# A change to a kernel

A Trainium2 kernel in raw Bass. Each change is traced through the code before it is run; then its result is given, and at the end why.

## The inputs

From the reference program:

~~~python
kernel_name = 'mk_seq_postln_d1_jaxref_r4_a90ee1'
~~~

The reference program's inputs, by name, type and shape:

~~~text
L0_attn_x: float32 [1, 4096, 512]
L0_attn_Wq: float32 [2048, 512]
L0_attn_Wk: float32 [512, 512]
L0_attn_Wv: float32 [512, 512]
L0_attn_Wo: float32 [512, 2048]
L0_ffn_SU_ug: float32 [512]
L0_ffn_SU_dp: float32 [2048]
L0_ffn_Wscale_ug: float32 [4096]
L0_ffn_Wscale_dp: float32 [512]
L0_ffn_W_up: float32 [2048, 512]
L0_ffn_W_gate: float32 [2048, 512]
L0_ffn_W_down: float32 [512, 2048]
~~~

## The kernel

This version passes the check below. Parts that the changes do not touch are left out, as marked.

~~~python
from contextlib import ExitStack
import numpy as np
import concourse.bass as bass
from concourse import mybir
F32 = mybir.dt.float32
F32R = mybir.dt.float32r
ALU = mybir.AluOpType
ACT = mybir.ActivationFunctionType
AX_X = mybir.AxisListType.X
P = 128
T = 4096
D = 512
DC = D // P
H, KV, HD = 16, 4, 128
G = H // KV
MT = 512
NM = T // MT
CH = 128
NCH = MT // CH
F = 2048
FB = F // P
EPS = 1e-5
BASE = 1152
ZEROINGS = 18
def f32(ap):
    return ap.bitcast(F32)
ORDER_PE = """
J21 U03 C11 C12 Z10 J22 J23 J24 Z11 U10 C13 U11 D1 J30 Z12 J31 C20 U12 Z13 C21 T2 U13 J32 J33 Z20 J34 Z21 C22
U20 U21 C23 D2 Z22 U22 J00' Z23 T3 U23 C30 J01' Z30 C31 C32 J02' J03' U30 J04' Z31 U31 V0' Z32 J10' Z33 C33 V1'
C00' T0' C01' U32 U33 D3 J11' J12' Z00' U00' J13' Z01' J14' U01' V2' V3' C02' C03' Z02' J20' D0' Z03' T1' U02'
C10'
"""
ORDER_ACT = """
O02 A10 X20 S21 O03 L20 A11 N11 X21 L21 S22 S23 X22 S24 L22 X23 N12 A12 O10 L23 X24 A13 O11 L24 S30 N13 S31 X30
A20 N20 O12 K2 X31 A21 O13 L30 L31 S32 S33 N21 X32 H0' S34 H1' A22 N22 H2' O20 X33 L32 H3' A23 X34 L33 N23 O21
O22 L34 S00' K3 N30 O23 A30 X00' S01' A31 N31 L00' X01' S02' L01' S03' A32 X02' O30 L02' S04' X03' N32 O31 L03'
W0' N33 X04' L04' S10' A33 W1' X10' K0' A00' N00' O32 A01' O33 L10' S11' S12' X11' N01' O00' L11' S13' X12' N02'
L12' S14' X13' O01' L13' W2' X14' L14' W3' A02' A03' N03' S20' K1' N10'
"""
ORDER_DVE = """
N10 R20 A10 P12 E20 P13 M21 P14 R21 N11 A11 E21 Q2 M22 R22 M23 E22 R23 M24 E23 R24 N12 A12 P21 E24 A13 Y1 P22
M30 N13 P23 R30 P24 M31 A20 R31 E30 K2 E31 N20 A21 Q3 M32 R32 M33 N21 E32 R33 H0' M34 H1' A22 N22 H2' R34 E33 Y2
H3' A23 E34 N23 P31 P32 P33 M00' K3 N30 P34 R00' A30 E00' Q0' M01' A31 R01' N31 E01' M02' R02' M03' A32 E02'
R03' M04' E03' N32 R04' W0' N33 E04' M10' A33 R10' W1' E10' K0' A00' N00' A01' P01' Y3 P02' P03' M11' P04' R11'
Q1' E11' N01' M12' R12' M13' E12' N02' R13' M14' E13' R14' W2' E14' W3' A02' A03' N03' Y0' P11' K1' M20'
"""
ORDER_POOL = """
G10 I21 L20 G11 L21 I22 I23 I24 L22 L23 G12 L24 I30 G13 I31 G20 L30 G21 I32 L31 I33 I34 G22 L32 L33 G23 L34 I00'
G30 I01' L00' G31 I02' L01' I03' G32 L02' I04' L03' L04' I10' G33 G00' L10' G01' I11' I12' L11' I13' L12' I14'
L13' L14' G02' G03' I20'
"""
ORDER_SP = """
O02 O03 O10 O11 Y1 O12 O13 B3' B1' S0' O20 B2' Y2 B0' O21 O22 O23 O30 O31 O32 O33 Y3 O00' O01' Y0'
"""
def events_in(order):
    return [(w[0], int(w[1]), int((w[2:].rstrip("'")) or 0), int(w[-1] == "'")) for w in order.split()]
EVENTS = {"PE": events_in(ORDER_PE), "ACT": events_in(ORDER_ACT), "DVE": events_in(ORDER_DVE),
          "POOL": events_in(ORDER_POOL), "SP": events_in(ORDER_SP)}
START_PE = """
J00 J01 V0 V1 J02 V2 J03 V3 J04 J10 J11 T0 J12 C00 J13 C01 Z00 J14 U00 C02 Z01 J20 U01 C03 Z02 U02 Z03 D0 T1 C10
"""
START_ACT = """
w00 H0 H1 H2 H3 w01 w02 w03 w04 w05 S00 S01 w06 X00 W0 X01 L00 w07 W1 L01 w08 S02 w09 W2 X02 w10 L02 S03 w11 W3 X03
w12 L03 S04 w13 S10 X04 w14 L04 S11 X10 K0 N00 L10 S12 X11 A00 L11 S13 X12 A01 N01 w15 L12 X13 S14 O00 L13 A02 N02
w16 X14 L14 S20 O01 A03 N03 K1 N10
"""
START_DVE = """
w00 H0 H1 H2 H3 w01 w02 w03 w04 w05 M00 R00 M01 w06 R01 E00 W0 E01 w07 W1 Q0 w08 M02 R02 W2 E02 P01 M03 w10 R03
W3 E03 P02 M04 P03 R04 w12 M10 E04 R10 P04 M11 E10 K0 N00 w13 R11 M12 E11 A00 R12 M13 w14 E12 A01 N01 R13 Q1 E13 M14
A02 N02 R14 w15 E14 w16 A03 N03 Y0 P11 K1 M20
"""
START_POOL = """
I00 I01 L00 L01 I02 w09 L02 I03 w11 L03 I04 I10 L04 I11 L10 I12 G00 L11 I13 G01 L12 I14 L13 G02 L14 I20 G03
"""
START_SP = """
B3 B1 S0 B2 B0 O00 O01 Y0
"""
def start_events(order):
    return [(kind, a, b, 1) for kind, a, b, _ in events_in(order)]
START = {"PE": start_events(START_PE), "ACT": start_events(START_ACT), "DVE": start_events(START_DVE),
         "POOL": start_events(START_POOL), "SP": start_events(START_SP)}
def first_tile(order, pieces):
    for piece, before in pieces:
        order = order.replace(before, piece + " " + before, 1)
    return events_in(order)
FIRST_TILE = {"ACT": first_tile(ORDER_ACT, (("w17", "O02"), ("w18", "X20"), ("w19", "L20"), ("w20", "S22"), ("w21", "X23"), ("w22", "L23"), ("w23", "O11"))),
              "DVE": first_tile(ORDER_DVE, (("w17", "N10"), ("w18", "P12"), ("w19", "E21"), ("w20", "M23"), ("w21", "A12"), ("w22", "Y1"), ("w23", "P23"))),
              "POOL": first_tile(ORDER_POOL, ())}
POOL_PIECES = (9, 11)
NU = KV * NCH
NR = KV * (G + 1)
NT = G + 1
XS = 3
NW = H + KV + DC
NB = 3
JOBS = [e for e in EVENTS["PE"] if e[0] in "JVTD"]
def job_bank(kind, a, b=0):
    return [e[:3] for e in JOBS].index((kind, a, b)) % NB
START_JOBS = [e[:3] for e in START["PE"] if e[0] in "JVTD"]
START_ROUND = (job_bank("D", 0), job_bank("T", 1), job_bank("J", 2, 0), NB, NB + 1)
START_BANK = {job: START_ROUND[i % (NB + 2)] for i, job in enumerate(START_JOBS[:12])}
START_BANK.update({("T", 0, 0): START_ROUND[2], ("J", 1, 2): START_ROUND[1], ("J", 1, 3): NB + 1, ("J", 1, 4): START_ROUND[0]})
START_BANK.update({job: job_bank(*job) for job in START_JOBS[-3:]})
def bank_index(kind, a, b, where):
    return START_BANK[kind, a, b] if where == "start" else job_bank(kind, a, b)
def start_job_before(bank, before):
    found = [job for job in START_JOBS[:before] if START_BANK[job] == bank]
    return [found[-1] + (1, 0)] if found else []
def jobs_before(kind, a, b, d, where):
    if where == "start":
        return start_job_before(START_BANK[kind, a, b], START_JOBS.index((kind, a, b)))
    bank = job_bank(kind, a, b)
    order = [e + (body,) for body in (-1, 0) for e in JOBS if job_bank(*e[:3]) == bank]
    back = order[:order.index((kind, a, b, d, 0))][::-1]
    found = []
    for e in back:
        if where == "end":
            if e[4] == -1 or e[3] == 0:
                return found + [e]
        else:
            found.append(e)
            if e[4] == 0 or e[3] == 1:
                return found
    return found
LAST_PE = """
J21 U03 C11 C12 Z10 J22 J23 J24 Z11 U10 C13 U11 D1 J30 Z12 J31 C20 U12 Z13 C21 T2 U13 J32 J33 Z20 J34 Z21 C22
U20 U21 C23 D2 Z22 U22 Z23 T3 U23 C30 Z30 C31 C32 U30 Z31 U31 Z32 C33 U32 Z33 U33 D3
"""
LAST_DVE = """
N10 R20 A10 P12 E20 P13 M21 P14 R21 N11 A11 E21 Q2 M22 R22 M23 E22 R23 M24 E23 R24 N12 A12 P21 E24 A13 Y1 P22
M30 N13 P23 R30 P24 M31 A20 R31 E30 K2 E31 N20 A21 Q3 M32 R32 M33 N21 E32 R33 M34 A22 N22 R34 E33 Y2
A23 E34 N23 K3 N30 A30 A31 N31 P31 P32 A32 N32 N33 A33 P33 P34 Y3
"""
LAST_POOL = """
G10 I21 L20 G11 L21 I22 I23 I24 L22 L23 G12 L24 I30 G13 I31 G20 L30 G21 I32 L31 I33 I34 G22 L32 G23 L33 L34
G30 G31 G32 G33
"""
LAST_TILE = {"PE": events_in(LAST_PE), "DVE": events_in(LAST_DVE), "POOL": events_in(LAST_POOL)}
W_PARTS = ("g0", "g1", "u1", "S1", "S2", "S3", "S4")
X_PARTS = ("a0", "a1", "T2", "T1", "T3", "T4", "b1")
PRODUCTS = ("g0", "g1", "S2", "S1", "S3", "u1", "S4")
NP = len(PRODUCTS)
TWO = 2 * MT
NS2 = T // TWO
def phases(nc, xT, wq, wk, wv, cosT, sinT, x, wo, su, consts, wd, sd, wsd, wg, wu, wsg, wsu, num_d, den_d, rden_d, x1_d, x2_d, wd_d, out):
    ctx = ExitStack()
    NC = T // CH
    WP = 8
    QC = D // NM
    KB = DC // 2
    XR, HS, WDS = 2, 3, 3
    ZL = 5
    KZ = NS2 * 2 * FB - ZL
    with ctx:
        def sem(name):
            return ctx.enter_context(nc.semaphore(name))
        def at(kb, name, shape, dt=F32):
            return nc.alloc_sbuf_tensor_at(name, shape, dt, offset=int(BASE + 1024 * kb))
        wqh, wql = at(0, "wqh", [P, H, DC, HD], F32R), at(32, "wql", [P, H, DC, HD], F32R)
        wvh, wvl = at(88, "wvh", [P, DC, KV * HD], F32R), at(104, "wvl", [P, DC, KV * HD], F32R)
        wkh, wkl = at(96, "wkh", [P, KV, DC, HD], F32R), at(112, "wkl", [P, KV, DC, HD], F32R)
        rq, rk, rv = at(32, "rq", [P, H, DC, HD]), at(112, "rk", [P, KV, DC, HD]), at(104, "rv", [P, DC, KV * HD])
        xah, xal = at(124, "xah", [P, DC, MT], F32R), at(140, "xal", [P, DC, MT], F32R)
        Vh, Vl = at(132, "Vh", [P, NCH, KV * HD], F32R), at(148, "Vl", [P, NCH, KV * HD], F32R)
        Qh = [at(160 + 10 * i, f"Qh{i}", [P, G + 1, MT], F32R) for i in range(2)]
        Ql = [at(180 + 10 * i, f"Ql{i}", [P, G + 1, MT], F32R) for i in range(2)]
        tb = [at(64 + 2 * i, f"tb{i}", [P, MT]) for i in range(NT)]
        pr = [at(74 + 2 * i, f"pr{i}", [P, MT]) for i in range(G)]
        xst = at(82, "xst", [P, XS, MT])
        no = [at(120 + 2 * i, f"no{i}", [P, G, CH]) for i in range(2)]
        Kth, Ktl = at(156, "Kth", [P, NCH, HD], F32R), at(158, "Ktl", [P, NCH, HD], F32R)
        Ah = [at(200 + 2 * i, f"Ah{i}", [P, G, CH], F32R) for i in range(2)]
        Al = [at(204 + 2 * i, f"Al{i}", [P, G, CH], F32R) for i in range(2)]
        Kf, zc, dn = at(210, "Kf", [P, MT]), at(212, "zc", [P, MT]), at(214, "dn", [P, MT])
        cosb, sinb = at(216, "cosb", [P, MT]), at(218, "sinb", [P, MT])
        Sh = [at(220 + i / 2, f"Sh{i}", [P, HD], F32R) for i in range(2)]
        Sl = [at(221 + i / 2, f"Sl{i}", [P, HD], F32R) for i in range(2)]
        woh, wol = at(0, "woh", [P, H, D], F32R), at(32, "wol", [P, H, D], F32R)
        wor = at(32, "wor", [P, H, D])
        fa, fb = at(64, "fa", [P, FB, QC]), at(68, "fb", [P, FB, QC])
        fh, fl = at(72, "fh", [P, FB, QC], F32R), at(76, "fl", [P, FB, QC], F32R)
        fo = at(80, "fo", [P, FB, QC])
        scb = at(84, "scb", [P, D])
        da0, da = at(209.5, "da0", [P, NCH * H * CH // P]), at(86, "da", [P - P // NM, T * H // P])
        nt = [at(88 + 8 * i, f"nt{i}", [P, H, CH]) for i in range(2)]
        rb = [at(104 + 8 * i, f"rb{i}", [P, H * CH]) for i in range(2)]
        xr = [at(120 + 2 * i, f"xr{i}", [P, D]) for i in range(2)]
        oh = [at(124 + 8 * i, f"oh{i}", [P, H, CH], F32R) for i in range(2)]
        ol = [at(140 + 8 * i, f"ol{i}", [P, H, CH], F32R) for i in range(2)]
        x1 = [at(156 + 2 * i, f"x1{i}", [P, D]) for i in range(2)]
        xs, xb, xc = at(160, "xs", [P, DC, MT]), at(168, "xb", [P, DC, MT]), at(176, "xc", [P, DC, MT])
        xsh, xsl = at(184, "xsh", [P, DC, MT], F32R), at(192, "xsl", [P, DC, MT], F32R)
        x2 = at(200, "x2", [P, DC, MT])
        identb, had, hadr = at(208, "identb", [P, P]), at(208.5, "had", [P, P]), at(209, "hadr", [P, P], F32R)
        x_at = dict(zip(X_PARTS, ((124, 128), (140, 144), (22, 26), (30, 34), (38, 42), (46, 50), (54, 58))))
        xh = [at(x_at[n][0], f"xch{i}", [P, KB, MT], F32R) for i, n in enumerate(X_PARTS)]
        xl = [at(x_at[n][1], f"xcl{i}", [P, KB, MT], F32R) for i, n in enumerate(X_PARTS)]
        xq = at(104, "xcr", [P, 2, DC, MT])
        xt = [at(k, f"xct{i}", [P, KB, MT]) for i, k in enumerate((210, 214, 218, 176))]
        wh = [at(k, f"wch{i}", [P, NP, KB, P], F32R) for i, k in enumerate((96, 4))]
        wl = [at(k, f"wcl{i}", [P, NP, KB, P], F32R) for i, k in enumerate((64, 11))]
        wr = [at(k, f"wcr{i}", [P, 2, DC, P]) for i, k in enumerate((88, 84))]
        ws = at(92, "wcs", [P, 4, KB, P])
        wdr = [at(k, f"wdr{i}", [P, D]) for i, k in enumerate((0, 2, 154))]
        wdh, wdl = [at(72 + 4 * i, f"wdh{i}", [P, D], F32R) for i in range(2)], [at(74 + 4 * i, f"wdl{i}", [P, D], F32R) for i in range(2)]
        hb = [at(200 + 2 * f if f < 4 else 18 + 2 * (f - 4) if f < 6 else 180 + 2 * (f - 6), f"hb{f}", [P, MT])
              for f in range(FB)]
        p1, u2, u3 = at(62, "p1", [P, MT]), at(132, "u2", [P, MT]), at(134, "u3", [P, MT])
        ga, gb, ub = at(136, "ga", [P, MT]), at(148, "gb", [P, MT]), at(150, "ub", [P, MT])
        tha, thb = at(138, "tha", [P, MT]), at(152, "thb", [P, MT])
        hh = [at(k, f"hh{i}", [P, MT], F32R) for i, k in enumerate((120, 156, 80))]
        hl = [at(k + 2, f"hl{i}", [P, MT], F32R) for i, k in enumerate((120, 156, 80))]
        wdz = [at(22 + 2 * i, f"wdz{i}", [P, D], F32R) for i in range(2 * ZL)]
        hz = [at(22 + 4 * ZL + 2 * i, f"hz{i}", [P, MT], F32R) for i in range(2 * ZL)]
        x1r = [at(160 + 8 * i, f"x1r{i}", [P, NCH, D]) for i in range(2)]
        small = iter(range(0, 768, 32))
        def little(name, n):
            first = [next(small) for _ in range(-(-n // 8))][0]
            return at(222 + first / 1024, name, [P, n])
        minus1, carry, onesd = little("minus1", 1), little("carry", KV), little("onesd", P // G)
        neghalf, suc, sdc = little("neghalf", 1), little("suc", DC), little("sdc", FB)
        stats, mv, ve, rstd = little("stats", 6), little("mv", 2), little("ve", 1), little("rstd", 1)
        sg, su2 = little("sg", FB), little("su2", FB)
        cstats, cmv, cve, crstd = little("statsc", 6), little("mvc", 2), little("vec", 1), little("rstdc", 1)
        pj = [ctx.enter_context(nc.psum_tensor(f"pj{i}", [P, MT], F32)) for i in range(NB)]
        psc = [ctx.enter_context(nc.psum_tensor(f"psc{i}", [P, G * CH], F32)) for i in range(2)]
        pnum = [ctx.enter_context(nc.psum_tensor(f"pnum{i}", [P, G * CH], F32)) for i in range(2)]
        pst = ctx.enter_context(nc.psum_tensor("pst", [P, KV * HD], F32))
        jobs_at = pj + pnum
        free = sorted(range(NB), key=lambda i: max(k for k, e in enumerate(JOBS) if not e[3] and job_bank(*e[:3]) == i))
        banks = [pj[free[0]], psc[0], psc[1], pj[free[1]], pj[free[2]], pnum[0], pnum[1], pst]
        py, pt, ph = [banks[0], banks[3]], [banks[i][:, :].rearrange("p (c t) -> p c t", c=DC) for i in (2, 1)], banks[4:]
        banks = [banks[:4], banks[4:]]
        x_v = x.rearrange("(n p) d -> n p d", p=CH)
        x1_v = x1_d.rearrange("(n p) d -> n p d", p=CH)
        out_v = out.rearrange("(n p) d -> n p d", p=CH)
        wa_in = [sem(f"wa_in{i}") for i in range(NW)]
        c_in, wa_hi, wa_lo, wa_lo_pool, zeroed = sem("c_in"), sem("wa_hi"), sem("wa_lo"), sem("wa_lo_pool"), sem("zeroed")
        xst_in = [sem(f"xst_in{i}") for i in range(DC)]
        xa_hi, xa_lo = sem("xa_hi"), sem("xa_lo")
        s_hi, s_lo = sem("s_hi"), sem("s_lo")
        cs_in = sem("cs_in")
        passed = sem("passed")
        j_done, v_done, t_done, dn_done = sem("j_done"), sem("v_done"), sem("t_done"), sem("dn_done")
        shifted, cos_done, sin_done, rot_done = sem("shifted"), sem("cos_done"), sem("sin_done"), sem("rot_done")
        exp_done, f_done, hi_done = sem("exp_done"), sem("f_done"), sem("hi_done")
        lo_done = sem("lo_done")
        v_hi, v_lo, t_hi, t_lo = sem("v_hi"), sem("v_lo"), sem("t_hi"), sem("t_lo")
        state_zero = sem("state_zero")
        z_scan, z_carry, z_product = sem("z_scan"), sem("z_carry"), sem("z_product")
        sc_done, a_hi, a_ready = sem("sc_done"), sem("a_hi"), sem("a_ready")
        sc_free = sem("sc_free")
        state_done = sem("state_done")
        num_free = sem("num_free")
        den_free = sem("den_free")
        unit_done = sem("unit_done")
        num_out = [sem("num_out0"), sem("num_out1")]
        den_out = sem("den_out")
        wo_in = [sem("wo_in0"), sem("wo_in1")]
        mat_in, had_ready = sem("mat_in"), sem("had_ready")
        wo_hi, wo_lo = sem("wo_hi"), sem("wo_lo")
        d_in, d_step, d_out = sem("d_in"), sem("d_step"), sem("d_out")
        nt_in = [sem("nt_in0"), sem("nt_in1")]
        rb_in = [sem("rb_in0"), sem("rb_in1")]
        xr_in = [sem("xr_in0"), sem("xr_in1")]
        o_done, o_hi, o_lo = sem("o_done"), sem("o_hi"), sem("o_lo")
        y_done = sem("y_done")
        r_done = sem("r_done")
        ln_step, rstd_done, x1_ready = sem("ln_step"), sem("rstd_done"), sem("x1_ready")
        x1_out = [sem("x1_out0"), sem("x1_out1")]
        tr_done = sem("tr_done")
        tr_free = sem("tr_free")
        bf_step, xs_hi = sem("bf_step"), sem("xs_hi")
        xs_lo = sem("xs_lo")
        had_done = sem("had_done")
        had_free = sem("had_free")
        x2_out = sem("x2_out")
        f_in, sc_in, sd_ready = sem("f_in"), sem("sc_in"), sem("sd_ready")
        f_step, f_hi, f_lo, f_mm, f_w, f_out = sem("f_step"), sem("f_hi"), sem("f_lo"), sem("f_mm"), sem("f_w"), sem("f_out")
        w_in, wd_in = [sem(f"wc_in{i}") for i in range(XR)], [sem(f"wd_in{i}") for i in range(WDS)]
        w_hi, w_lo, w_sum = sem("wc_hi"), sem("wc_lo"), sem("wc_sum")
        csc_in, sc_step = sem("scale_in"), sem("scale_step")
        xq_in = [sem(f"xcr_in{i}") for i in range(4)]
        x_sum, x_hi, x_lo = sem("xc_sum"), sem("xc_hi"), sem("xc_lo")
        product_done = sem("product_done")
        chain_out = sem("chain_out")
        sum_done = sem("sum_done")
        tanh_done, silu_done = sem("tanh_done"), sem("silu_done")
        ha_done, hb_done = sem("ha_done"), sem("hb_done")
        h_hi, h_lo, wd_hi, wd_lo = sem("h_hi"), sem("h_lo"), sem("wd_hi"), sem("wd_lo")
        d_done, yb_done, y_free = sem("down_done"), sem("yb_done"), sem("y_free")
        lnc_step, rc_done, o_ready = sem("lnc_step"), sem("rc_done"), sem("o_ready")
        x1_in = [sem(f"x1_in{i}") for i in range(2)]
        o_out = [sem(f"o_out{i}") for i in range(2)]
        def heads(a, i):
            return a[:, i * (H // WP):(i + 1) * (H // WP)].rearrange("p h n -> p (h n)")
        def flat(a):
            return a.rearrange("p c t -> p (c t)")
        def wide(a):
            return a.rearrange("p a c t -> p (a c t)")
        def raw_w(n, name):
            k = int(name[1])
            return flat(wr[n % XR][:, "gu".index(name[0]), k * KB:(k + 1) * KB])
        def raw_x(name):
            k = int(name[1])
            return flat(xq[:, "ab".index(name[0]), k * KB:(k + 1) * KB])
        def sum_w(k):
            return flat(ws[:, k - 1])
        def sum_x(k):
            return flat(xt[k - 1])
        def x_source(i):
            return sum_x(int(X_PARTS[i][1])) if X_PARTS[i][0] == "T" else raw_x(X_PARTS[i])
        W_PIECES = ((0, 2), (2, 3), (3, 7))
        def w_source(n, i):
            return (wr[n % XR][:, 0].rearrange("p c t -> p (c t)"), raw_w(n, "u1"), wide(ws[:]))[i]
        def gate_up_banks(m, f):
            g = banks[m % 2]
            return g[f % 2], g[2], g[3]
        def result_banks(k):
            m, half = k // (2 * FB), k // FB % 2
            return banks[m % 2 if half else 1 - m % 2]
        def down_parts(k):
            if k < KZ:
                return wdh[k % 2], wdl[k % 2], hh[k % HS], hl[k % HS]
            return wdz[k - KZ], wdz[k - KZ + ZL], hz[k - KZ], hz[k - KZ + ZL]
        def wait_used(eng, k, back):
            if k >= KZ:
                eng.wait_ge(product_done, NS2 * FB * NP)
                return
            k -= back
            if k >= 0:
                if k % FB == FB - 1:
                    eng.wait_ge(yb_done, (k // FB + 1) * NCH)
                else:
                    eng.wait_ge(d_done, k - k // FB + 1)
# ... lines 336 to 343 left out
        def piece(i):
            kind, g, c = order[i]
            if kind == "V":
                return wv[:, g], rv[:, g, :], wvh[:, g, :], wvl[:, g, :]
            return [a.rearrange("p c e -> p (c e)") for a in
                    ((wk[:, g], rk[:, g], wkh[:, g], wkl[:, g]) if c == 0 else
                     (wq[:, G * g + c - 1], rq[:, G * g + c - 1], wqh[:, G * g + c - 1], wql[:, G * g + c - 1]))]
        block = ctx.enter_context(nc.Block())
        def bodies(eng, name, body):
            body(-1, START[name], "start")
            body(0, FIRST_TILE.get(name, EVENTS[name]), "first")
            with eng.Fori(1, NM - 1) as m:
                body(m, EVENTS[name], "middle")
            body(NM - 1, LAST_TILE.get(name, [e for e in EVENTS[name] if e[3] == 0]), "end")
        def piece_number(g, c):
            return 10 * g + c
        def piece_lo(i):
            if i in POOL_PIECES:
                return wa_lo_pool, POOL_PIECES.index(i) + 1
            return wa_lo, len([k for k in range(i + 1) if k not in POOL_PIECES])
        def upto(m, d, per_tile, i):
            return m * per_tile + ((d + 1) * per_tile + i + 1)
        def steps(eng, step):
            for j in range(NCH):
                step(0, j, j)
            with eng.Fori(1, NM - 1) as m:
                for j in range(NCH):
                    step(m, j, NCH + j)
            for j in range(NCH):
                step(NM - 1, j, NC - NCH + j)
        LAST = NM - 1
        @block.tensor
        def _(pe):
            def transposes(s, n, at):
                pe.wait_ge(x1_ready, n + 1)
                if at >= 2:
                    pe.wait_ge(tr_free, n - 1)
                for c in range(DC):
                    last = nc.tensor.transpose(pt[s][:, c, :], x1[s][:, c * P:(c + 1) * P], identb[:, :])
                last.then_inc(tr_done, 1)
            def transform(mt, first):
                pe.wait_ge(xs_lo, mt + 1)
                pe.wait_ge(f_w, mt + 2 if isinstance(mt, int) and mt + 1 == LAST else mt + 1)
                if not first:
                    pe.wait_ge(had_free, mt * DC)
                for c in range(DC):
                    nc.tensor.matmul(ph[c][:, :], hadr[:, :], xsh[:, c, :], start=True, stop=False)
                    last = nc.tensor.matmul(ph[c][:, :], hadr[:, :], xsl[:, c, :], start=False, stop=True)
                    last.then_inc(had_done, 1)
            def fold(q):
                pe.wait_ge(f_lo, q + 1)
                if isinstance(q, int) and q == LAST:
                    pe.wait_ge(f_w, q)
                pe.wait_ge(had_free, (LAST - 1) * DC if isinstance(q, int) and q == LAST else q * DC)
                for i in range(2):
                    b = slice(i * FB // 2, (i + 1) * FB // 2)
                    nc.tensor.matmul(ph[i][:, :], hadr[:, :], flat(fh[:, b]), start=True, stop=False)
                    last = nc.tensor.matmul(ph[i][:, :], hadr[:, :], flat(fl[:, b]), start=False, stop=True)
                last.then_inc(f_mm, 1)
            def head(s, h, at):
                if at == 0 and h % (H // WP) == 0:
                    pe.wait_ge(wo_lo, h // (H // WP) + 1)
                for i, (a, b) in enumerate(((oh, woh), (oh, wol), (ol, woh))):
                    last = nc.tensor.matmul(py[s][:, :], a[s][:, h, :], b[:, h, :], start=(h == 0 and i == 0),
                                            stop=(h == H - 1 and i == 2))
                return last
            def between(kind, g, c):
                if (kind, g, c) == ("U", 3, 2):
                    pe.wait_ge(o_lo, 1)
                    pe.wait_ge(f_done, (NM + 1) * NR)
                    for h in range(0, H // 4):
                        head(0, h, 0)
# ... lines 416 to 444 left out
            def bank_released(m, e, where):
                released(m, jobs_before(*e, where))
            def released(m, jobs):
                for kind, g, c, d, body in jobs:
                    if kind == "J":
                        pe.wait_ge(f_done, upto(m, d + body, NR, g * (G + 1) + c))
                    elif kind == "V":
                        pe.wait_ge(v_lo, upto(m, d + body, NCH, g))
                    elif kind == "T":
                        pe.wait_ge(t_lo, upto(m, d + body, KV, g))
                    else:
                        pe.wait_ge(den_free, upto(m, d + body, KV, g))
# ... lines 457 to 544 left out
            def last_transform(c, bank):
                pe.wait_ge(xs_lo, NM)
                pe.wait_ge(ha_done, c + 4)
                nc.tensor.matmul(bank[:, :], hadr[:, :], xsh[:, c, :], start=True, stop=False)
                nc.tensor.matmul(bank[:, :], hadr[:, :], xsl[:, c, :], start=False, stop=True).then_inc(had_done, 1)
            def product(m, f, i, bank, start):
                n = m * FB + f
                w = W_PARTS.index(PRODUCTS[i])
                if f == 0:
                    pe.wait_ge(x_lo, m * NP + i + 1)
                k = 0
                for c in range(KB):
                    for a, b in ((wh, xh), (wh, xl), (wl, xh)):
                        last = nc.tensor.matmul(bank[:, :], a[n % 2][:, w, c, :], b[i][:, c, :],
                                                start=(start and k == 0), stop=(k == 5), skip_group_check=True)
                        k += 1
                last.then_inc(product_done, 1)
# ... lines 562 to 636 left out
            def wo_hi_part(i):
                act.wait_ge(wo_in[i // 2 % 2], 16 * (i // 4) + 16)
                nc.scalar.activation(heads(woh, i), heads(wor, i), ACT.Copy).then_inc(wo_hi, 1)
            def upper(s, n, at):
                act.wait_ge(o_done, n + 1)
                if at == 0:
                    act.wait_ge(j_done, (NM + 1) * NR)
                if at == 1:
                    act.wait_ge(unit_done, (NM + 1) * NU)
                    act.wait_ge(state_done, (NM + 1) * NU)
                if at >= 2:
                    act.wait_ge(y_done, n - 1)
                nc.scalar.activation(flat(oh[s][:]), flat(nt[s][:]), ACT.Copy).then_inc(o_hi, 1)
# ... lines 650 to 666 left out
            def columns(s, j, n, stage1):
                act.wait_ge(tr_done, n + 1)
                if stage1 is not None:
                    act.wait_ge(bf_step, stage1)
                for c in range(DC):
                    last = nc.scalar.activation(xs[:, c, j * CH:(j + 1) * CH], pt[s][:, c, :], ACT.Copy,
                                                scale=suc[:, c:c + 1])
                last.then_inc(tr_free, 1)
            def split(mt):
                act.wait_ge(bf_step, mt * 4 + 4)
                act.wait_ge(had_done, mt * DC)
                nc.scalar.activation(flat(xsh[:]), flat(xc[:]), ACT.Copy).then_inc(xs_hi, 1)
            def fold_hi(q):
                act.wait_ge(f_step, q * 10 + 10)
                if not isinstance(q, int) or q:
                    act.wait_ge(f_mm, q)
                nc.scalar.activation(flat(fh[:]), flat(fb[:]), ACT.Copy).then_inc(f_hi, 1)
            def fold_out(q):
                act.wait_ge(f_mm, q + 1)
                if not isinstance(q, int) or q:
                    act.wait_ge(f_out, q * 16)
                for b in range(FB):
                    c = b % (FB // 2) * QC
                    last = nc.scalar.activation(fo[:, b, :], ph[b // (FB // 2)][:, c:c + QC], ACT.Copy, scale=sdc[:, b:b + 1])
                last.then_inc(f_w, 1)
            def evict(mt):
                act.wait_ge(x2_out, mt * 16)
                for c in range(DC):
                    act.wait_ge(had_done, mt * DC + c + 1)
                    nc.scalar.activation(x2[:, c, :], ph[c][:, :], ACT.Copy, scale=float(D) ** -0.5).then_inc(had_free, 1)
# ... lines 697 to 725 left out
            def weights_hi(n, i):
                if n < NS2 * FB:
                    act.wait_ge(w_in[n % XR], 32 * (n // XR + 1))
                    if n == 0:
                        act.wait_ge(o_lo, 2 * NC)
                    if i == 2:
                        act.wait_ge(w_sum, 4 * n + 4)
                    if n >= 2:
                        act.wait_ge(product_done, (n - 1) * NP)
                    a, b = W_PIECES[i]
                    nc.scalar.activation(wide(wh[n % 2][:, a:b]), w_source(n, i), ACT.Copy).then_inc(w_hi, 1)
            def columns_hi(m, i):
                if m < NS2:
                    if X_PARTS[i][0] == "T":
                        act.wait_ge(x_sum, 4 * m + (1, 3, 2, 4)[int(X_PARTS[i][1]) - 1])
                    else:
                        act.wait_ge(xq_in[("a0", "a1", "b0", "b1").index(X_PARTS[i])], 16 * (m + 1))
                    if m:
                        act.wait_ge(product_done, m * FB * NP)
                    nc.scalar.activation(flat(xh[i]), x_source(i), ACT.Copy).then_inc(x_hi, 1)
            def down_hi(k):
                act.wait_ge(wd_in[k % WDS], 16 * (k // WDS + 1))
                wait_used(act, k, 2)
                nc.scalar.activation(down_parts(k)[0][:, :], wdr[k % WDS][:, :], ACT.Copy).then_inc(wd_hi, 1)
            def second_hi(m, f):
                k = m * 2 * FB + FB + f
                act.wait_ge(hb_done, m * FB + f + 1)
                wait_used(act, k, HS)
                nc.scalar.activation(down_parts(k)[2][:, :], hb[f][:, :], ACT.Copy).then_inc(h_hi, 1)
                down_hi(k)
# ... lines 756 to 807 left out
            def last_out(c, bank):
                act.wait_ge(had_done, LAST * DC + c + 1)
                nc.scalar.activation(xs[:, c, :], bank[:, :], ACT.Copy, scale=float(D) ** -0.5).then_inc(had_free, 1)
            def piece_hi(i):
                _, raw_w, hi, _ = piece(i)
                act.wait_ge(wa_in[i], 16)
                nc.scalar.activation(hi, raw_w, ACT.Copy).then_inc(wa_hi, 1)
# ... lines 815 to 897 left out
            def norm(s, n):
                dve.wait_ge(rstd_done, n + 1)
                nc.vector.tensor_scalar(x1[s][:, :], x1[s][:, :], mv[:, 0:1], rstd[:, 0:1], ALU.subtract,
                                        ALU.mult).then_inc(x1_ready, 1)
            def butterflies(mt, k):
                if k == 0:
                    dve.wait_ge(tr_free, mt * NCH + NCH)
                else:
                    dve.wait_ge(bf_step, mt * 4 + 2)
                    dve.wait_ge(xs_lo, mt)
                src, dst, v = ((xs, xb, "p (a b) t -> p b a t"), (xb, xc, "p (b a) t -> p b a t"))[k]
                i, o = src[:].rearrange(v, b=2), dst[:].rearrange(v, b=2)
                nc.vector.tensor_tensor(o[:, 0], i[:, 0], i[:, 1], ALU.add).then_inc(bf_step, 1)
                nc.vector.tensor_tensor(o[:, 1], i[:, 0], i[:, 1], ALU.subtract).then_inc(bf_step, 1)
            def wo_lo_part(i):
                dve.wait_ge(wo_hi, i + 1)
                nc.vector.tensor_tensor(heads(wol, i), heads(wor, i), f32(heads(woh, i)),
                                        ALU.subtract).then_inc(wo_lo, 1)
            def columns_lo(mt):
                dve.wait_ge(xs_hi, mt + 1)
                if not isinstance(mt, int) or mt > 0:
                    dve.wait_ge(had_done, mt * DC)
                nc.vector.tensor_tensor(flat(xsl[:]), flat(xc[:]), f32(flat(xsh[:])), ALU.subtract).then_inc(xs_lo, 1)
            def divide(s, n, half):
                dve.wait_ge(nt_in[s], half * 16 + 16)
                dve.wait_ge(rb_in[s], half * 16 + 16)
                nc.vector.tensor_tensor(flat(nt[s][:]), flat(nt[s][:]), rb[s][:, :], ALU.mult).then_inc(o_done, 1)
            def lower(s, n):
                dve.wait_ge(o_hi, n + 1)
                for i in range(2):
                    b = slice(i * H // 2, (i + 1) * H // 2)
                    nc.vector.tensor_tensor(flat(ol[s][:, b]), flat(nt[s][:, b]), f32(flat(oh[s][:, b])),
                                            ALU.subtract).then_inc(o_lo, 1)
            def fold_lo(q):
                dve.wait_ge(f_hi, q + 1)
                nc.vector.tensor_tensor(flat(fl[:]), flat(fb[:]), f32(flat(fh[:])), ALU.subtract).then_inc(f_lo, 1)
            def reciprocals(k, a):
                dve.wait_ge(d_in, 16 * (k + 1))
                nc.vector.tensor_scalar_add(a[:, :], a[:, :], 1e-6).then_inc(d_step, 1)
                dve.wait_ge(d_step, 2 * k + 1)
                nc.vector.reciprocal(a[:, :], a[:, :]).then_inc(d_step, 1)
# ... lines 939 to 988 left out
            def weights_lo(n, i):
                if n < NS2 * FB:
                    dve.wait_ge(w_hi, 3 * n + ((1, 3, 2)[i] if n == 0 else i + 1))
                    a, b = W_PIECES[i]
                    nc.vector.tensor_tensor(wide(wl[n % 2][:, a:b]), w_source(n, i), f32(wide(wh[n % 2][:, a:b])),
                                            ALU.subtract).then_inc(w_lo, 1)
            def columns_lo2(m, i):
                if m < NS2:
                    dve.wait_ge(x_hi, m * NP + i + 1)
                    nc.vector.tensor_tensor(flat(xl[i]), x_source(i), f32(flat(xh[i])), ALU.subtract).then_inc(x_lo, 1)
            def down_lo(k):
                dve.wait_ge(wd_hi, k + 1)
                nc.vector.tensor_tensor(down_parts(k)[1][:, :], wdr[k % WDS][:, :], f32(down_parts(k)[0][:, :]),
                                        ALU.subtract).then_inc(wd_lo, 1)
            def residual(k, t):
                i = k * NCH + t
                dve.wait_ge(yb_done, i + 1)
                dve.wait_ge(x1_in[k % 2], 16 * (k // 2 + 1))
                nc.vector.tensor_tensor(x1r[k % 2][:, t, :], result_banks(k * FB)[t][:, :], x1r[k % 2][:, t, :],
                                        ALU.add).then_inc(y_free, 1)
            def row_norm(k, t):
                i = k * NCH + t
                dve.wait_ge(y_free, i + 1)
                nc.vector.bn_stats(cstats[:, :], x1r[k % 2][:, t, :]).then_inc(lnc_step, 1)
                dve.wait_ge(lnc_step, i * 3 + 1)
                nc.vector.sem_inc(passed, 1)
                nc.vector.bn_aggr(cmv[:, :], cstats[:, :]).then_inc(lnc_step, 1)
                dve.wait_ge(lnc_step, i * 3 + 2)
                nc.vector.tensor_scalar_add(cve[:, :], cmv[:, 1:2], EPS).then_inc(lnc_step, 1)
            def row_normed(k, t):
                i = k * NCH + t
                dve.wait_ge(rc_done, i + 1)
                nc.vector.tensor_scalar(x1r[k % 2][:, t, :], x1r[k % 2][:, t, :], cmv[:, 0:1], crstd[:, 0:1], ALU.subtract,
                                        ALU.mult).then_inc(o_ready, 1)
            def second_lo(m, f):
                k = m * 2 * FB + FB + f
                dve.wait_ge(h_hi, k + 1)
                nc.vector.tensor_tensor(down_parts(k)[3][:, :], hb[f][:, :], f32(down_parts(k)[2][:, :]),
                                        ALU.subtract).then_inc(h_lo, 1)
                down_lo(k)
# ... lines 1029 to 1090 left out
            def lower_piece(i):
                _, raw_w, hi, lo = piece(i)
                dve.wait_ge(wa_hi, i + 1)
                nc.vector.tensor_tensor(lo, raw_w, f32(hi), ALU.subtract).then_inc(wa_lo, 1)
# ... lines 1095 to 1190 left out
            def inverse_root(n):
                pool.wait_ge(ln_step, n * 3 + 3)
                nc.gpsimd.tensor_tensor(rstd[:, :], ve[:, :], neghalf[:, :], ALU.pow).then_inc(rstd_done, 1)
            def scaled(q):
                pool.wait_ge(f_in, q * 16 + 16)
                if not isinstance(q, int) or q:
                    pool.wait_ge(f_lo, q)
                row = scb[:, q * QC:(q + 1) * QC] if isinstance(q, int) else scb[:, bass.ts(q, QC)]
                for i in range(2):
                    b = slice(i * FB // 2, (i + 1) * FB // 2)
                    nc.gpsimd.tensor_tensor(fb[:, b, :], fa[:, b, :], row[:, None, :].broadcast_to([P, FB // 2, QC]),
                                            ALU.mult).then_inc(f_step, 1)
            def sums(q, k):
                src, dst = (fb, fa) if k % 2 == 0 else (fa, fb)
                pool.wait_ge(f_step, q * 10 + (2 + 2 * k))
                i = src[:].rearrange("p (a b c) n -> p b a (c n)", b=2, c=1 << k)
                o = dst[:].rearrange("p (a b c) n -> p b a (c n)", b=2, c=1 << k)
                nc.gpsimd.tensor_tensor(o[:, 0], i[:, 0], i[:, 1], ALU.add).then_inc(f_step, 1)
                nc.gpsimd.tensor_tensor(o[:, 1], i[:, 0], i[:, 1], ALU.subtract).then_inc(f_step, 1)
# ... lines 1210 to 1228 left out
            def weight_sums(n):
                if n < NS2 * FB:
                    pool.wait_ge(w_in[n % XR], 32 * (n // XR + 1))
                    if n:
                        pool.wait_ge(w_lo, 3 * n)
                    nc.gpsimd.tensor_tensor(sum_w(1), raw_w(n, "u0"), raw_w(n, "u1"), ALU.add).then_inc(w_sum, 1)
                    nc.gpsimd.tensor_tensor(sum_w(3), raw_w(n, "g0"), raw_w(n, "u0"), ALU.subtract).then_inc(w_sum, 1)
                    pool.wait_ge(w_sum, 4 * n + 1)
                    nc.gpsimd.tensor_tensor(sum_w(2), sum_w(1), raw_w(n, "g0"), ALU.subtract).then_inc(w_sum, 1)
                    pool.wait_ge(w_sum, 4 * n + 3)
                    nc.gpsimd.tensor_tensor(sum_w(4), raw_w(n, "g1"), sum_w(2), ALU.subtract).then_inc(w_sum, 1)
            def column_sum(m, i):
                if m < NS2:
                    if i == 0:
                        for q in range(4):
                            pool.wait_ge(xq_in[q], 16 * (m + 1))
                        if m:
                            pool.wait_ge(x_lo, m * NP)
                    if i >= 2:
                        pool.wait_ge(x_sum, 4 * m + 2 * i - 3)
                    k, a, b = ((1, raw_x("b0"), raw_x("a0")), (3, raw_x("b1"), raw_x("b0")), (2, raw_x("b1"), sum_x(1)),
                               (4, raw_x("a1"), sum_x(2)))[i]
                    nc.gpsimd.tensor_tensor(sum_x(k), a, b, ALU.subtract).then_inc(x_sum, 1)
            def row_root(k, t):
                i = k * NCH + t
                pool.wait_ge(lnc_step, i * 3 + 3)
                nc.gpsimd.tensor_tensor(crstd[:, :], cve[:, :], neghalf[:, :], ALU.pow).then_inc(rc_done, 1)
# ... lines 1256 to 1311 left out
            def load_wo(i):
                sp.wait_ge(j_done, NM * NR + 5 * (i + 1))
                if i >= 2:
                    sp.wait_ge(wo_hi, 2 * (i - 1))
                sp.dma_start(wor[:, i * G:(i + 1) * G, :], wo[:, i * G:(i + 1) * G]).then_inc(wo_in[i % 2], 16)
            def load_factors(s, n):
                row = rden_d[n:n + 1, :] if isinstance(n, int) else rden_d[bass.ds(n, 1), :]
                sp.dma_start(rb[s][:, :], row.broadcast_to([P, H * CH])).then_inc(rb_in[s], 16)
            def load_numerators(s, n):
                sp.dma_start(nt[s][:, :, :], num_d[n]).then_inc(nt_in[s], 16)
            def store_down(q):
                cols = slice(q * QC, (q + 1) * QC) if isinstance(q, int) else bass.ts(q, QC)
                sp.wait_ge(f_w, q + 1)
                sp.dma_start(wd_d[:, :, cols], fo[:, :, :]).then_inc(f_out, 16)
            def rows(d, p):
                return d.rearrange("n h t -> (n h t)").rearrange("(p q) -> p q", p=p)
            def store_factors(k, a):
                part = rden_d[0:NCH] if k == 0 else rden_d[NCH:]
                sp.wait_ge(d_step, 2 * k + 2)
                sp.dma_start(part.rearrange("n k -> (n k)").rearrange("(p q) -> p q", q=a.shape[1]), a[:, :]).then_inc(d_out, 16)
            def early():
                for c in range(XS):
                    sp.wait_ge(xst_in[c], 16 * (NM + 1))
                sp.wait_ge(xst_in[DC - 1], 16 * NM)
                sp.wait_ge(den_out, NM * KV * 16)
                sp.dma_start(da0[:, :], rows(den_d[0:NCH], P)).then_inc(d_in, 16)
                load_wo(0)
                for i in range(2):
                    sp.wait_ge(num_out[i], NM * NU * 8)
                sp.wait_ge(v_done, (NM + 1) * NCH)
                load_numerators(0, 0)
                load_wo(1)
# ... lines 1344 to 1405 left out
            def load_weights(n):
                if n < NS2 * FB:
                    if n >= XR:
                        sp.wait_ge(w_lo, 3 * (n - XR + 1))
                    for i, w in enumerate((wg, wu)):
                        sp.dma_start(wr[n % XR][:, i].rearrange("p c n -> p (c n)"),
                                     w[:, n % FB].rearrange("p c n -> p (c n)")).then_inc(w_in[n % XR], 16)
            def load_down(k):
                if k < NS2 * 2 * FB:
                    if k >= WDS:
                        sp.wait_ge(wd_lo, k - WDS + 1)
                    sp.dma_start(wdr[k % WDS][:, :], wd_d[:, k % FB, :]).then_inc(wd_in[k % WDS], 16)
            def load_columns(m, q):
                half, k = q // 2, q % 2
                sp.dma_start(xq[:, half, k * KB:(k + 1) * KB, :],
                             x2_d[2 * m + half, :, k * KB:(k + 1) * KB, :]).then_inc(xq_in[q], 16)
            def load_rows(k):
                if k < 2 * NS2:
                    if k >= 2:
                        sp.wait_ge(o_out[k % 2], 16 * NCH * (k // 2))
                    sp.dma_start(x1r[k % 2][:, :, :], x1_v[k * NCH:(k + 1) * NCH].rearrange("t p d -> p t d"))\
                        .then_inc(x1_in[k % 2], 16)
            def write_out(k, t):
                sp.wait_ge(o_ready, k * NCH + t + 1)
                sp.dma_start(out_v[k * NCH + t], x1r[k % 2][:, t, :]).then_inc(o_out[k % 2], 16)
# ... lines 1431 to 1457 left out
            def load_piece(i):
                sp.dma_start(piece(i)[1], piece(i)[0]).then_inc(wa_in[i], 16)
# ... lines 1460 to 1518 left out
def kernel(L0_attn_x, L0_attn_Wq, L0_attn_Wk, L0_attn_Wv, L0_attn_Wo, L0_ffn_SU_ug, L0_ffn_SU_dp,
# ... lines 1520 to 1524 left out
    def cols(v, n):
        return lay(np.asarray(v).reshape(n, P).T)
# ... lines 1527 to 1554 left out
    for name, v in arrays.items():
        feed[f"in_{name}"] = v
        a[name] = nc.dram_tensor(f"in_{name}", v.shape, F32, kind="ExternalInput").ap()
    out = nc.dram_tensor("out", [T, D], F32, kind="ExternalOutput").ap()
    def scratch(name, shape):
        return nc.dram_tensor(name, shape, F32).ap()
# ... lines 1561 to 1571 left out
~~~

## The check

Each version is built for the chip and then run in the instruction-level simulator with its race detector on. The run must end, and the outputs must be finite and agree with the reference within bounds. A version can fail by a data race, a semaphore race, a deadlock, NaN or inf, wrong values, a read of memory that it has not written, or a refusal by the build. The simulator fills memory that was never written with NaN and refuses most reads of bytes that still belong to an earlier tile.

## Change 1, to the kernel above

~~~diff
--- before.py
+++ after.py
@@ -26,8 +26,8 @@
     return ap.bitcast(F32)
 ORDER_PE = """
 J21 U03 C11 C12 Z10 J22 J23 J24 Z11 U10 C13 U11 D1 J30 Z12 J31 C20 U12 Z13 C21 T2 U13 J32 J33 Z20 J34 Z21 C22
-U20 U21 C23 D2 Z22 U22 J00' Z23 T3 U23 C30 J01' Z30 C31 C32 J02' J03' U30 J04' Z31 U31 V0' Z32 J10' Z33 C33 V1'
-C00' T0' C01' U32 U33 D3 J11' J12' Z00' U00' J13' Z01' J14' U01' V2' V3' C02' C03' Z02' J20' D0' Z03' T1' U02'
+U20 U21 C23 Z22 U22 J00' Z23 D2 T3 U23 C30 J01' Z30 C31 C32 J02' J03' U30 J04' Z31 U31 V0' Z32 J10' Z33 C33 V1'
+C00' D3 T0' C01' U32 U33 J11' J12' Z00' U00' J13' Z01' J14' U01' V2' V3' C02' C03' Z02' J20' Z03' D0' T1' U02'
 C10'
 """
 ORDER_ACT = """
@@ -39,8 +39,8 @@
 """
 ORDER_DVE = """
 N10 R20 A10 P12 E20 P13 M21 P14 R21 N11 A11 E21 Q2 M22 R22 M23 E22 R23 M24 E23 R24 N12 A12 P21 E24 A13 Y1 P22
-M30 N13 P23 R30 P24 M31 A20 R31 E30 K2 E31 N20 A21 Q3 M32 R32 M33 N21 E32 R33 H0' M34 H1' A22 N22 H2' R34 E33 Y2
-H3' A23 E34 N23 P31 P32 P33 M00' K3 N30 P34 R00' A30 E00' Q0' M01' A31 R01' N31 E01' M02' R02' M03' A32 E02'
+M30 N13 P23 R30 P24 M31 A20 R31 E30 K2 E31 N20 A21 Q3 M32 R32 M33 N21 E32 R33 H0' M34 H1' A22 N22 H2' R34 E33
+H3' A23 E34 N23 Y2 P31 P32 P33 M00' K3 N30 P34 R00' A30 E00' Q0' M01' A31 R01' N31 E01' M02' R02' M03' A32 E02'
 R03' M04' E03' N32 R04' W0' N33 E04' M10' A33 R10' W1' E10' K0' A00' N00' A01' P01' Y3 P02' P03' M11' P04' R11'
 Q1' E11' N01' M12' R12' M13' E12' N02' R13' M14' E13' R14' W2' E14' W3' A02' A03' N03' Y0' P11' K1' M20'
 """
@@ -124,12 +124,12 @@
     return found
 LAST_PE = """
 J21 U03 C11 C12 Z10 J22 J23 J24 Z11 U10 C13 U11 D1 J30 Z12 J31 C20 U12 Z13 C21 T2 U13 J32 J33 Z20 J34 Z21 C22
-U20 U21 C23 D2 Z22 U22 Z23 T3 U23 C30 Z30 C31 C32 U30 Z31 U31 Z32 C33 U32 Z33 U33 D3
+U20 U21 C23 Z22 U22 Z23 D2 T3 U23 C30 Z30 C31 C32 U30 Z31 U31 Z32 C33 U32 Z33 U33 D3
 """
 LAST_DVE = """
 N10 R20 A10 P12 E20 P13 M21 P14 R21 N11 A11 E21 Q2 M22 R22 M23 E22 R23 M24 E23 R24 N12 A12 P21 E24 A13 Y1 P22
-M30 N13 P23 R30 P24 M31 A20 R31 E30 K2 E31 N20 A21 Q3 M32 R32 M33 N21 E32 R33 M34 A22 N22 R34 E33 Y2
-A23 E34 N23 K3 N30 A30 A31 N31 P31 P32 A32 N32 N33 A33 P33 P34 Y3
+M30 N13 P23 R30 P24 M31 A20 R31 E30 K2 E31 N20 A21 Q3 M32 R32 M33 N21 E32 R33 M34 A22 N22 R34 E33
+A23 E34 N23 Y2 K3 N30 A30 A31 N31 P31 P32 A32 N32 N33 A33 P33 P34 Y3
 """
 LAST_POOL = """
 G10 I21 L20 G11 L21 I22 I23 I24 L22 L23 G12 L24 I30 G13 I31 G20 L30 G21 I32 L31 I33 I34 G22 L32 G23 L33 L34
~~~

### Trace

1. Hunks in order.
 - ORDER_PE: D2 moves from before `Z22` to after `Z23`, so behind J00'. D3 moves from after `U33` to between C00' and T0'. D0' moves behind Z03'. JOBS is read from this list, so `job_bank`, `free`, `py` and `ph` may change.
 - ORDER_DVE: Y2 moves from after E33 to after N23, still before P31.
 - LAST_PE: D2 moves behind Z23.
 - LAST_DVE: Y2 moves behind N23.
 - No shape, address or semaphore target is edited.

2. Job numbers. Old: J34 10, D2 11, J00' 12, T3 13, J01' 14, J02' 15, J03' 16, J04' 17, V0' 18, J10' 19, V1' 20, T0' 21, D3 22, J11' 23, and so on to J20' 29, D0' 30, T1' 31.
 New: J00' is 11, D2 12, D3 21, T0' 22; the rest keep their numbers. D0' still stands between J20' and T1'.
 Modulo 3: J00' goes from bank 0 to 2, D2 from 2 to 0, D3 from 1 to 0, T0' from 0 to 1.

3. Does the start body still hand over the right banks? `START_ROUND` uses D0 (0), T1 (1) and J20 (2), all unchanged, so START_BANK is unchanged. In the first tile J21 (0, bank 0) looks back to D0 of body -1, J22 (bank 1) to T1 and J23 (bank 2) to J20. These are the last start users of those banks, so the hand-over holds.

4. New predecessors by `jobs_before` in the first and middle tiles: J00' waits for J32; D2 for J33; T3 for J34 as before; J01' for J00'; J02' for D2; J03' for T3; D3 for V0'; T0' for J10'; J12' for D3; J13' for T0'. All are recomputed from JOBS, and `released` picks `f_done`, `v_lo`, `t_lo` or `den_free` by kind. So every bank reuse has its matching wait. What remains is whether some wait points forward in an engine's order.

5. D2 and Y2. The names suggest that P fills `pr`, D reduces it, and Y evicts the result to `dn`; the D, P and Y bodies are left out. PE now runs `Z22 U22 J00' Z23 D2`. DVE runs `H3' A23 E34 N23 Y2`. J00' needs the H pieces and Z23 needs A or N work of unit 23; both precede Y2 on DVE. Had Y2 stayed ahead of H3', Y2 would wait for D2, D2 stand behind J00', and J00' wait for H3': a cycle. The DVE hunk removes it. J33's release (E33) also comes before Y2. P31, the next writer of `pr`, stays after Y2, so D2 has finished reading by then.

6. J01' behind J00' is the tight one: only `Z23 D2 T3 U23 C30` lies between them on PE. DVE must reach E00' through `P31 P32 P33 M00' K3 N30 P34 R00' A30 E00'`. Does any of these need PE work after J01'? K3 needs T3, and A30 needs C30: both earlier. N30 would be fatal if it read the result of Z30, which follows J01'.
 In the start lists N00 precedes A00 and N01 follows A01, while PE runs `C01 Z00 J14 U00 C02 Z01`. That fits N splitting the state before Z of the same chunk updates it, with N01 waiting for Z00. It also explains N33 being kept in the last tile for U33. On that reading N30 needs only earlier PE work. The body is left out, so this is inferred.

7. The same chain on ACT: `S00' K3 N30 O23 A30 X00'`. O23 needs U23, before J01'. Pool: `I00' G30 I01'`; G30 precedes I01', and I01' is the first item that needs J01'. Could `f_done` come from L00'? Pool has I01' ahead of L00', so that would be a cycle. The separate names `hi_done` and `lo_done` fit the L steps, leaving `f_done` to E. The increment is not printed. On that reading the new wait costs time but closes no cycle.

8. D3 and T0'. D3 waits for V0' (W0' on DVE) and P34, both reached without T0' or later PE work: W0' and P34 precede K0'. T0' waits for J10' (E10'); DVE has `M10' A33 R10' W1' E10' K0'`, and C33 and V1' precede T0' on PE. ACT reaches X10' before K0', and O32, which needs U32, comes only after K0'. So T0' standing before U32 is safe.

9. J12' waits for Y3. DVE reaches it through `K0' A00' N00' A01' P01' Y3`. A01' needs C01', and on ACT O32 stands before it, needing U32. Pool's L10' before G01' may need ACT past O33, hence U33. PE order `C00' D3 T0' C01' U32 U33 J11' J12'` puts all of that ahead of J12'. M11', the first to need J11', is after Y3. P01' before Y3 is the old order; D3 is now issued earlier, so it helps.

10. SP: `O20 B2' Y2 B0' O21`. A later Y2 delays B0' and the stores O21 on. B0' refills for the next tile, not for H3', which uses the earlier B3'. ACT's O22 needs at most the O20 store, ahead of Y2; O23 may need O21's store, and Y2 on DVE needs nothing of O23. No cycle appears.

11. D0' after Z03': Z03' needs N03', and DVE has `A03' N03' Y0'`. This matches the start order `Z02 U02 Z03 D0 T1`.

12. Last tile. For "end", primed jobs of body 0 are skipped: D2 finds J33, T3 finds J34, D3 finds D2. LAST_DVE has `N23 Y2 K3`, so T3 and D2 are both issued by then, and Y3 is last.

13. Phase banks. Old last uses by bank were 9, 22, 11, giving `free` = [0, 2, 1]. New: bank 0 has D3 at 21, bank 1 T3 at 13, bank 2 J32 at 8, giving [2, 1, 0]. `py[0]` is `pj[2]`: `between` at U32 waits for `f_done` at `(NM + 1) * NR`, covering J32. `ph[0]` is the D3 bank, as before. `py[1]` becomes `pj[1]`, last used by T3 instead of D2. Is its readout ordered before the first head on side 1? That wait is partly left out, but g=3 state work on PE needs K3's hi and lo halves, and it precedes any such head on the same in-order queue. The Trainium skill's PSUM page has two engines in one bank and quadrant raise a collision, so this order matters; it looks held.

14. Weighing: no certain fault follows from the printed lines. The riskiest new access is J01' into bank 2 after J00', closed by `pe.wait_ge(f_done, ...)` in `released`; its liveness depends on E00' not needing Z30 or J01'. Second is `py[1]` after T3. The matched DVE hunks and recomputed waits point to a pass, with a deadlock as the main alternative.

Verdict before the run: it passes the check (chance of passing: 80 in 100).

### Result

The version deadlocked.

~~~text
DeadlockException: Deadlock detected!
simulate(): machine quiescent with 5 timeline(s) still parked — deadlock:
  Core 0: DVE waits for PE, PE waits for DVE.
  The program has branches, so an instruction said to be still to come may never run.
  Core 0: DVE is stuck at I-12775 (EventSemaphore, just before kernel.py:1119): t_done (Sem141) is 8 and must be >= 9. PE I-1062 (Matmult, kernel.py:497) would add 1, but comes 4 instructions after I-1058, where PE is stuck; 7 more instructions would add to it.
  Core 0: PE is stuck at I-1058 (EventSemaphore, just before kernel.py:497): f_done (Sem148) is 45 and must be >= 46. DVE I-12776 (TensorScalarPtr, kernel.py:1119) would add 1, but comes 1 instruction after I-12775, where DVE is stuck; 34 more instructions would add to it.
  Core 0: PL is stuck at I-16664 (EventSemaphore, just before kernel.py:1277): sc_free (Sem162) is 32 and must be >= 33. DVE I-12780 (TensorTensor, kernel.py:1148) would add 1, but comes 3 instructions after I-12775, where DVE is stuck; 31 more instructions would add to it.
  Core 0: SP is stuck at I-17868 (DMACopy, kernel.py:1449): num_free (Sem164) is 30 and must be >= 31. ACT I-8849 (Activation, kernel.py:866) would add 1, but comes 7 instructions after I-8839, where ACT is stuck; 33 more instructions would add to it.
  Core 0: ACT is stuck at I-8839 (EventSemaphore, just before kernel.py:846): t_done (Sem141) is 8 and must be >= 9. PE I-1062 (Matmult, kernel.py:497) would add 1, but comes 4 instructions after I-1058, where PE is stuck; 7 more instructions would add to it.
~~~

## Trying a fix

PE and DVE wait for each other in the first tile. With the counts' one-tile offset, `t_done` 9 is T0' and `f_done` 46 is J10'. The change put D3 before T0' in ORDER_PE, so D3 became job 21 (bank 0) and T0' job 22 (bank 1). The predecessor of T0' in bank 1 is J10', job 19, so T0' waits for E10'. The instruction of DVE that would make `f_done` 46 itself waits for `t_done` 9: likely because `Kf` is single and T0' must read it before E10' refills it. Step 8 missed that backward edge. T0' needs a bank whose release does not need E10'. Placing D3 directly behind T0' gives T0' job 21 and predecessor V0', and leaves D3 ahead of C01', U32 and U33. T1', T2 and T3 look back to no such J.

~~~diff
--- before.py
+++ after.py
@@ -28,5 +28,5 @@
 J21 U03 C11 C12 Z10 J22 J23 J24 Z11 U10 C13 U11 D1 J30 Z12 J31 C20 U12 Z13 C21 T2 U13 J32 J33 Z20 J34 Z21 C22
 U20 U21 C23 Z22 U22 J00' Z23 D2 T3 U23 C30 J01' Z30 C31 C32 J02' J03' U30 J04' Z31 U31 V0' Z32 J10' Z33 C33 V1'
-C00' D3 T0' C01' U32 U33 J11' J12' Z00' U00' J13' Z01' J14' U01' V2' V3' C02' C03' Z02' J20' Z03' D0' T1' U02'
+C00' T0' D3 C01' U32 U33 J11' J12' Z00' U00' J13' Z01' J14' U01' V2' V3' C02' C03' Z02' J20' Z03' D0' T1' U02'
 C10'
 """
~~~

T0' then waits for `v_lo` of V0', which D3 already got past in the failed run. Its completion frees E10', and D3 behind it waits for that. DVE had reached E10' without C01', U32 or U33, so the early D3 should close no cycle. `free` becomes [2, 0, 1]: `py[1]` again follows D2 and `ph[0]` follows D3, as in the passing kernel. The left-out waits of the later phases and of the last tile are the remaining risk. Chance of passing: 85 in 100.

The patched version passed the check.

The passing run confirms that T0' ahead of D3 removes the cycle, with D3 still before C01', U32 and U33 and the D2, Y2 and D0' moves kept. The patch cures the fault. It gives up D3 ahead of T0': D3 now waits for J10' instead of V0'. That E10' waits for T0' because of `Kf` is a reading of left-out lines. The patched version was not run on a chip.

## Why change 1 failed

The rule comes from `job_bank`, `released` and the message: a job's bank must not be released by a step that waits for that job. Before the change T0' was followed by D3 in `JOBS`, so T0' stood behind V0' in bank 0, and D3, which E10' does not need, stood behind J10' in bank 1. On a chip the same waits could never be met; the Trainium skill's hang page lists unsatisfiable semaphore waits as a cause of hangs.

The trace in hindsight. Step 8 went wrong. It took up the new edge, T0' behind J10' (E10'), then walked DVE's list up to E10'. Its "both reached without T0' or later PE work" covered V0' and P34, the conditions for D3. For E10' it took DVE standing at the event to mean that it could run, and did not ask what E10' itself waits for. So its "T0' standing before U32 is safe" does not hold, and step 14, which ranked J01' and `py[1]` as the riskiest, left this edge out of the weighing.

The printed code raised the question. `Kf` is one `[P, MT]` buffer without an index, unlike `Qh` and `Ql`, which have two; if it holds the K head, group 1's must not replace group 0's before T0' has read it. The old order also fits: T0' followed V0' in its bank, T1' followed V3', T2 followed D1 and T3 followed J34, never the next group's c = 0 job.

The bank recount in steps 2 to 4 holds. For steps 6 and 7, the failed run had already got as far as E04' in the first tile, and the patched version keeps the orders they weigh and ran to the end. So did the orders of steps 5, 10 and 11. The bank neighbours in steps 9 and 13, and that of D3 in step 12, belong to the job order with D3 ahead of T0', which no run carried past the deadlock.

To carry over. When a reordered job list reassigns rotating PSUM banks, take each job's new predecessor and check that the step releasing its bank does not wait for that job, directly or through what it waits for, for instance through a single-buffered operand such as `Kf`.
